# A change to a kernel

A Trainium2 kernel in raw Bass. Each change is traced through the code before it is run; then its result is given, and at the end why.

## The inputs

From the reference program:

~~~python
kernel_name = 'mk_early_fusion_d1_tok_img1024_r4_dc9029'
~~~

The reference program's inputs, by name, type and shape:

~~~text
x: float32 [32, 3, 96, 96]
txt: float32 [32, 77, 256]
L0_tok_Wp: float32 [768, 256]
L0_tok_bp: float32 [256]
L0_tok_ln1_g: float32 [768]
L0_tok_ln1_b: float32 [768]
L0_tok_ln2_g: float32 [256]
L0_tok_ln2_b: float32 [256]
L0_attn_Wq: float32 [256, 256]
L0_attn_Wk: float32 [256, 256]
L0_attn_Wv: float32 [256, 256]
L0_attn_Wproj: float32 [256, 256]
L0_attn_lq1: float32 [16]
L0_attn_lk1: float32 [16]
L0_attn_lq2: float32 [16]
L0_attn_lk2: float32 [16]
L0_ffn_w_gate: float32 [704, 256]
L0_ffn_w_up: float32 [704, 256]
L0_ffn_w_down: float32 [256, 704]
~~~

## The kernel

This version passes the check below. Parts that the changes do not touch are left out, as marked.

~~~python
import math
from contextlib import ExitStack
from functools import partial
import concourse.bass as bass
import numpy as np
from concourse import mybir
F32 = mybir.dt.float32
F32R = mybir.dt.float32r
I32 = mybir.dt.int32
ALU = mybir.AluOpType
ACT = mybir.ActivationFunctionType
AXX = mybir.AxisListType.X
P = 128
NSEQ, C_IN, HW, PATCH = 32, 3, 96, 16
SIDE = HW // PATCH
NIMG = SIDE * SIDE
NTXT = 77
T = NIMG + NTXT
D = 256
KD = D // P
PD = PATCH * PATCH * C_IN
KP = PD // P
NPATCH = NSEQ * NIMG
PT = NPATCH // P
ROWS = NSEQ * T
FT = (ROWS + P - 1) // P
LAST = ROWS - (FT - 1) * P
HX = D + 2
NH = 8
SH = 2 * NH
HD = D // SH
VD = D // NH
GS = 4
NG = SH // GS
CH = P // HD
INTER = 704
KI = (INTER + P - 1) // P
HALF = INTER // 2
# ... lines 39 to 41 left out
LN_EPS = 1e-5
RMS_EPS = float(np.finfo(np.float32).eps)
# ... lines 44 to 48 left out
def after(engine, sem, value):
    if not (isinstance(value, int) and value <= 0):
        engine.wait_ge(sem, value)
def blocks(ap, n):
    return ap.rearrange("p (b e) -> p b e", e=n)
def spread(ap, n):
    return ap.unsqueeze(2).broadcast_to([ap.shape[0], ap.shape[1], n])
def pass_wait(engine, passed):
    engine.sem_inc(passed, 1)
def newton(dve, root_made, step, i, v, r, a, b, rs):
    dve.wait_ge(root_made, i + 1)
    dve.tensor_tensor(a, r, r, ALU.mult).then_inc(step, 1)
    dve.wait_ge(step, 3 * i + 1)
    dve.scalar_tensor_tensor(b, a, -0.5, v, ALU.mult, ALU.mult).then_inc(step, 1)
    dve.wait_ge(step, 3 * i + 2)
    dve.scalar_tensor_tensor(rs, b, 1.5, r, ALU.add, ALU.mult).then_inc(step, 1)
    dve.wait_ge(step, 3 * i + 3)
def early_fusion(nc, patches, txt, wp, bp, g1, b1, g2, b2, wqkv_t, wproj_t, lambdas, wgu, wdown,
                 cos_sin, out):
    h_dram = nc.dram_tensor("h_dram", (NPATCH, D), F32).ap()
    h2_dram = nc.dram_tensor("h2_dram", (FT * P, HX), F32).ap()
    with ExitStack() as ctx:
        def local(stack, name, shape, dt=F32):
            return stack.enter_context(nc.sbuf_tensor(name, shape, dt))
        sb = partial(local, ctx)
        def sem(name):
            return ctx.enter_context(nc.semaphore(name))
        dve_passed, pool_passed = sem("dve_passed"), sem("pool_passed")
        bank4 = ctx.enter_context(nc.psum_tensor("bank4", [P, 4, 512], F32))
        bank2 = ctx.enter_context(nc.psum_tensor("bank2", [P, 2, 512], F32))
        bank_a = ctx.enter_context(nc.psum_tensor("bank_a", [P, 512], F32))
        bank_b = ctx.enter_context(nc.psum_tensor("bank_b", [P, 512], F32))
        ident = sb("ident", [P, P])
        head_rows = sb("head_rows", [P, CH])
        wqkv_hi, wqkv_lo = sb("wqkv_hi", [P, KD, 3 * D], F32R), sb("wqkv_lo", [P, KD, 3 * D], F32R)
        wproj_hi, wproj_lo = sb("wproj_hi", [P, KD, D], F32R), sb("wproj_lo", [P, KD, D], F32R)
# ... lines 85 to 87 left out
        lam = sb("lam", [P, 1])
        def split3(pe, dst, a_hi, a_lo, w_hi, w_lo, chunks):
            passes = [(a, w, k) for k in range(chunks) for a, w in ((a_hi, w_hi), (a_hi, w_lo), (a_lo, w_hi))]
            for n, (a, w, k) in enumerate(passes):
                last = pe.matmul(dst, a(k), w(k), start=(n == 0), stop=(n == len(passes) - 1))
            return last
        part = ExitStack()
        sb = partial(local, part)
# ... lines 96 to 146 left out
        with nc.Block() as block:
# ... lines 148 to 278 left out
            def _(act):
                act.preload_act_table_set("natural_log_exp_and_others")
                def root(v, log, r, s_v, s_log, s_r, i):
                    act.wait_ge(s_v, i + 1)
                    act.activation(log, v, ACT.Ln).then_inc(s_log, 1)
                    act.wait_ge(s_log, i + 1)
                    act.activation(r, log, ACT.Exp, scale=-0.5).then_inc(s_r, 1)
# ... lines 286 to 303 left out
                act.activation(wproj_hi[:], wproj_raw[:], ACT.Copy).then_inc(s_whi, 1)
                act.wait_ge(s_q, 5)
                act.activation(wf[:], wn, ACT.Copy, scale=CODE).then_inc(s_q_act, 1)
                for n, (srcs, dsts) in enumerate(wgroups):
                    act.wait_ge(s_wtr, n + 1)
                    for hi, lo, at, width, rows in dsts:
                        i = act.activation(hi, weight_ps[n % 2][0:rows, at:at + width], ACT.Copy)
                    i.then_inc(s_wev, 1)
            @block.gpsimd
            def _(pool):
                pool.memset(ident[:], 0.0).then_inc(s_ident, 1)
                pool.memset(head_rows[:], 1.0).then_inc(s_ident, 1)
                pool.wait_ge(s_ident, 2)
                pool.affine_select(out=ident[:], in_=ident[:], compare_op=ALU.not_equal, fill=1.0, base=0,
                                   pattern=[[-1, P]], channel_multiplier=1).then_inc(s_ident, 1)
                pool.affine_select(out=head_rows[:], in_=head_rows[:], compare_op=ALU.is_ge, fill=0.0, base=0,
                                   pattern=[[-HD, CH]], channel_multiplier=1).then_inc(s_ident, 1)
                pool.wait_ge(s_ident, 4)
                pool.affine_select(out=head_rows[:], in_=head_rows[:], compare_op=ALU.is_ge, fill=0.0, base=HD - 1,
                                   pattern=[[HD, CH]], channel_multiplier=-1).then_inc(s_ident, 1)
                pool.wait_ge(s_small, 16 * 10)
                def gain(i):
                    after(pool, s_y4, i)
                    pool.wait_ge(s_y2, i + 1)
                    pool.tensor_tensor(y3[:], y2[:], gb2[:, 0, :], ALU.mult).then_inc(s_y3, 1)
                    pool.wait_ge(s_y3, i + 1)
                    after(pool, s_tst, 16 * i)
                    pool.tensor_tensor(y4[:], y3[:], gb2[:, 1, :], ALU.add).then_inc(s_y4, 1)
                gain(0)
                with pool.Fori(1, PT) as i:
                    gain(i)
            @block.tensor
            def _(pe):
                pe.wait_ge(s_wp, 16)
                pe.wait_ge(s_fold, 1)
                for k in range(KP):
                    mm = pe.matmul(bias_ps, b1_wide[:, k, :], wp_sb[:, k, :], start=(k == 0), stop=(k == KP - 1))
                mm.then_inc(s_bias_mm, 1)
                pe.wait_ge(s_ident, 5)
                pe.wait_ge(s_fold, 2)
                def patch_transposes(i):
                    pe.wait_ge(s_pn, i + 1)
                    after(pe, s_pev, i)
                    for k in range(KP):
                        at = k % (KP // 2) * P
                        mm = pe.transpose(bank2[:, k // (KP // 2), at:at + P], pn[:, k * P:(k + 1) * P], ident[:])
                    mm.then_inc(s_ptr, 1)
                def project(i):
                    pe.wait_ge(s_pev, i + 1)
                    after(pe, s_y1, i)
                    for k in range(KP):
                        mm = pe.matmul(tok_ps, p_t[:, k, :], wp_sb[:, k, :], start=(k == 0), stop=(k == KP - 1))
                    mm.then_inc(s_tok, 1)
                patch_transposes(0)
                project(0)
                patch_transposes(1)
                with pe.Fori(1, PT - 1) as i:
                    project(i)
                    patch_transposes(i + 1)
                project(PT - 1)
                pe.wait_ge(s_q, 9)
                pe.wait_ge(s_pad0, 3)
                for n, (srcs, dsts) in enumerate(wgroups):
                    after(pe, s_wlo, 2 + n - 1)
                    for m, (at, w) in enumerate(srcs):
                        mm = pe.transpose(weight_ps[n % 2][:, m * P:(m + 1) * P], wn_pad[:, at:at + P], ident[:])
                    mm.then_inc(s_wtr, 1)
        part.close()
        part = ExitStack()
        sb = partial(local, part)
# ... lines 374 to 466 stand in the diff
                              q_blk[:, c, at:at + GS, :].rearrange("p s t -> p (s t)"),
# ... lines 468 to 474 stand in the diff
                        mm = pe.matmul(pv_ps[s % 2][0:T, s // 2, :], pt[0:T, s, :], v_sb[0:T, s // 2, :],
# ... lines 476 to 530 stand in the diff
                    after(act, m["pv_made"], NG * (b - 1) + g + 1)
# ... lines 532 to 588 stand in the diff
                        table = sn[:, half, :].unsqueeze(1).broadcast_to([T, 2 * SH, HD // 2])
                        pool.tensor_tensor(dst[:, :, half, :], src[:, :, 1 - half, :], table,
                                           ALU.mult).then_inc(m["qk_sin"], 1)
                def mask(b, g):
                    pool.wait_ge(m["exp_made"], NG * b + g + 1)
                    pass_wait(pool, pool_passed)
# ... lines 595 to 722 stand in the diff
        sb = partial(local, part)
        xb, rb = sb("xb", [P, HX]), sb("rb", [P, D])
        xa, x_quot, x_exp, x_small, x_sum, x_code, x_deq = (sb(f"fx_{i}", [P, D]) for i in range(7))
        x_amax, x_short, x_scale, x_inv = (sb(f"fxb_{i}", [P, NB_X]) for i in range(4))
        fx_hi, fx_lo = sb("fx_hi", [P, KD, P], F32R), sb("fx_lo", [P, KD, P], F32R)
        gate, hid, h_quot, h_exp, h_small, h_sum, h_code = (sb(f"fh_{i}", [P, INTER]) for i in range(7))
        h_deq = sb("h_deq", [P, KI * P])
        h_amax, h_short, h_scale, h_inv = (sb(f"fhb_{i}", [P, NB_H]) for i in range(4))
        fh_hi, fh_lo = sb("fh_hi", [P, KI, P], F32R), sb("fh_lo", [P, KI, P], F32R)
        res = sb("res", [P, D])
        gate_ps = bank4[:, 0:2, 0:HALF]
        up_ps = bank4[:, 2:4, 0:HALF]
        down_ps = bank_a[:, 0:D]
        fxt_ps = bank_b[:, 0:KD * P]
        names = ("x_loaded r_loaded stored x_normed x_scales x_quot x_exp x_small x_sum x_coded x_deq xt_made "
                 "xt_high xt_low gate_made up_made silu_made hidden_made h_scales h_quot h_exp h_small h_sum h_coded "
                 "h_deq ht_made ht_high ht_low down_made out_made pad_zeroed")
        f = {n: sem("f_" + n) for n in names.split()}
        def ffn_pipeline(engine, steps):
            steps(-1)
            steps(0)
            with engine.Fori(1, FT - 1) as t:
                steps(t)
            steps(FT - 1)
            steps(FT)
        with nc.Block() as block:
            @block.sync
            def _(sp):
                def load(t):
                    after(sp, f["x_normed"], t)
                    sp.dma_start(xb[:], h2_dram[bass.ds(t * P, P), :]).then_inc(f["x_loaded"], 16)
                def load_residual(t):
                    after(sp, f["out_made"], t)
                    sp.dma_start(rb[:], h2_dram[bass.ds(t * P, P), 0:D]).then_inc(f["r_loaded"], 16)
                def store(t, rows):
                    sp.wait_ge(f["out_made"], t + 1)
                    sp.dma_start(out[bass.ds(t * P, rows), :], res[0:rows, :]).then_inc(f["stored"], 16)
                load(0)
                load(1)
                load_residual(0)
                load(2)
                with sp.Fori(3, FT) as t:
                    load(t)
                    store(t - 3, P)
                    load_residual(t - 2)
                for t in range(FT - 3, FT):
                    store(t, P if t < FT - 1 else LAST)
                    if t < FT - 1:
                        load_residual(t + 1)
                sp.wait_ge(f["stored"], 16 * FT)
            @block.vector
            def _(dve):
                dve.memset(h_deq[:, INTER:KI * P], 0.0).then_inc(f["pad_zeroed"], 1)
                def scales(i, src, amax, short, scale, inv, made, used):
                    dve.tensor_reduce(amax[:], blocks(src[:], BLK), AXX, ALU.max,
                                      apply_absolute_value=True).then_inc(f[made], 1)
                    dve.wait_ge(f[made], 4 * i + 1)
                    dve.tensor_scalar(short[:], amax[:], SHORT / 6.0, MIN_SCALE, ALU.mult, ALU.max).then_inc(f[made], 1)
                    after(dve, f[used], i)
                    dve.tensor_scalar(scale[:], amax[:], -1.0 / (6.0 * CODE), -MIN_SCALE / CODE,
                                      ALU.mult, ALU.min).then_inc(f[made], 1)
                    dve.wait_ge(f[made], 4 * i + 2)
                    dve.reciprocal(inv[:], short[:]).then_inc(f[made], 1)
                def codes(i, quot, exp, small, total, code, s_quot, s_exp, s_small, s_sum, s_coded, used):
# ... lines 787 to 791 left out
                    dve.scalar_tensor_tensor(total[:], exp[:], 1.5, small[:], ALU.max, ALU.add).then_inc(f[s_sum], 1)
# ... lines 793 to 824 left out
                def x_low(t):
                    dve.wait_ge(f["xt_high"], t + 1)
                    dve.tensor_tensor(fx_lo[:].rearrange("p k n -> p (k n)"), fxt_ps,
                                      fx_hi[:].bitcast(F32).rearrange("p k n -> p (k n)"), ALU.subtract).then_inc(f["xt_low"], 1)
                def steps(t):
                    if has(t, -1, FT - 2):
                        x_norm(t + 1)
                    if has(t, 0, FT - 1):
                        hidden(t)
                    if has(t, 1, FT):
                        h_low(t - 1)
                    if has(t, 0, FT - 1):
                        codes(t, h_quot, h_exp, h_small, h_sum, h_code, "h_quot", "h_exp", "h_small", "h_sum", "h_coded", "h_deq")
                    if has(t, 1, FT):
                        add_residual(t - 1)
                    if has(t, -1, FT - 2):
                        x_low(t + 1)
                ffn_pipeline(dve, steps)
            @block.gpsimd
            def _(pool):
# ... lines 845 to 859 left out
                def steps(t):
                    if has(t, -1, FT - 2):
                        x_dequantise(t + 1)
                    if has(t, 0, FT - 1):
                        h_quotient(t)
                        h_dequantise(t)
                ffn_pipeline(pool, steps)
            @block.scalar
            def _(act):
# ... lines 869 to 886 left out
                def x_high(t):
                    act.wait_ge(f["xt_made"], t + 1)
                    after(act, f["up_made"], t)
                    act.activation(fx_hi[:].rearrange("p k n -> p (k n)"), fxt_ps, ACT.Copy).then_inc(f["xt_high"], 1)
                def steps(t):
                    if has(t, -1, FT - 2):
                        x_shrink(t + 1)
                    if has(t, 0, FT - 1):
                        silu(t)
                    if has(t, 1, FT):
                        h_high(t - 1)
                    if has(t, 0, FT - 1):
                        h_shrink(t)
                    if has(t, -1, FT - 2):
                        x_high(t + 1)
                ffn_pipeline(act, steps)
            @block.tensor
            def _(pe):
                def gate_up(t):
                    pe.wait_ge(f["xt_low"], t + 1)
                    after(pe, f["silu_made"], t)
                    hi, lo = (lambda k: fx_hi[:, k, :]), (lambda k: fx_lo[:, k, :])
                    for n in range(4):
# ... lines 910 to 912 left out
                        mm = split3(pe, bank4[:, n, 0:HALF], hi, lo, lambda k: wgu_hi[:, k, cols],
# ... lines 914 to 917 left out
                def h_transposes(t):
                    pe.wait_ge(f["h_deq"], t + 1)
                    after(pe, f["ht_low"], t)
                    for k in range(KI):
                        mm = pe.transpose(bank2[:, k // 4, k % 4 * P:(k % 4 + 1) * P], h_deq[:, k * P:(k + 1) * P], ident[:])
# ... lines 923 to 928 left out
                def x_transposes(t):
                    pe.wait_ge(f["x_deq"], t + 1)
                    after(pe, f["xt_low"], t)
                    for k in range(KD):
                        mm = pe.transpose(fxt_ps[:, k * P:(k + 1) * P], x_deq[:, k * P:(k + 1) * P], ident[:])
                    mm.then_inc(f["xt_made"], 1)
                def steps(t):
                    if has(t, 0, FT - 1):
                        gate_up(t)
                    if has(t, 1, FT):
                        h_transposes(t - 1)
                        down(t - 1)
                    if has(t, -1, FT - 2):
                        x_transposes(t + 1)
# ... lines 943 to 976 left out
~~~

## The check

Each version is built for the chip and then run in the instruction-level simulator with its race detector on. The run must end, and the outputs must be finite and agree with the reference within bounds. A version can fail by a data race, a semaphore race, a deadlock, NaN or inf, wrong values, a read of memory that it has not written, or a refusal by the build. The simulator fills memory that was never written with NaN and refuses most reads of bytes that still belong to an earlier tile.

## Change 1, to the kernel above

~~~diff
--- before.py
+++ after.py
@@ -374,93 +374,97 @@
         hx = sb("hx", [P, D])
         hr = sb("hr", [P, D])
         xn = sb("xn", [P, D])
-        xt_hi, xt_lo = sb("xt_hi", [P, KD, T], F32R), sb("xt_lo", [P, KD, T], F32R)
+        xo_hi, xo_lo = sb("xo_hi", [P, 2 * KD, T], F32R), sb("xo_lo", [P, 2 * KD, T], F32R)
         sq = sb("sq", [P, 2 * D])
-        ssq, vq, rq, nqa, nqb, rsq = (sb(f"qk_{i}", [P, 2 * SH]) for i in range(6))
+        ssq = sb("ssq", [P, 2 * SH])
+        NV = 2 + NH + 2 * SH
+        var, root, root_a, root_b, rstd = (sb(f"var_{i}", [P, NV]) for i in range(5))
+        HEADS, QK = slice(2, 2 + NH), slice(2 + NH, NV)
+        moments = sb("moments", [P, 2, 2])
+        st_in, st_out = sb("st_in", [P, 6]), sb("st_out", [P, 6])
         qkn, qkc, qks, qkr = (sb(f"rope_{i}", [P, 2 * D]) for i in range(4))
         k_t = sb("k_t", [P, KD, T])
         q_blk = sb("q_blk", [P, KD, CH, T])
+        v_next = sb("v_next", [P, D])
         v_sb = sb("v_sb", [P, NH, VD + 1])
         pt = sb("pt", [P, SH, T])
-        s0, rs_1, ratio, eps0 = (sb(f"sum_{i}", [P, NH]) for i in range(4))
+        s0, rs_1, ratio, eps0, ssz = (sb(f"sum_{i}", [P, NH]) for i in range(5))
         w1, z, z2, o = (sb(f"mix_{i}", [P, D]) for i in range(4))
-        ssz, vz, rz, nza, nzb, rsz = (sb(f"hn_{i}", [P, NH]) for i in range(6))
-        ot_hi, ot_lo = sb("ot_hi", [P, KD, T], F32R), sb("ot_lo", [P, KD, T], F32R)
         h2 = sb("h2", [P, HX])
-        st3, ag3, v3, r3, n3a, n3b, rs3 = (sb(f"t3_{i}", [P, n]) for i, n in enumerate((6, 2, 1, 1, 1, 1, 1)))
-        st4, ag4, v4, r4, n4a, n4b = (sb(f"t4_{i}", [P, n]) for i, n in enumerate((6, 2, 1, 1, 1, 1)))
-        mix_ps = bank_a
+        xo_ps = bank_a[:, 0:4 * T].rearrange("p (c t) -> p c t", c=4)
+        proj_ps = bank_a[0:T, 0:D]
         qkt_ps = bank_b[:, 0:4 * T].rearrange("p (c t) -> p c t", c=4)
         qk_ps = bank4[:, 0, :]
         v_ps = bank4[:, 1, 0:D]
         sc_ps = [bank4[:, 2 + i, 0:GS * T] for i in range(2)]
         pv_ps = [bank2[:, i, 0:NH * (VD + 1)].rearrange("p (h d) -> p h d", h=NH) for i in range(2)]
-        names = ("hx_loaded hr_loaded h2_stored ln_stats ln_var ln_log ln_root ln_newton ln_applied "
-                 "xt_made xt_high xt_low qk_made v_made qk_squared qk_sums qk_var qk_log qk_root qk_newton "
-                 "qk_scaled qk_cos qk_sin qk_roped qkt_made kt_copied q_blocked v_copied scores_made "
-                 "exp_made masked pv_made mix_step z_sums z_squared z_var z_log z_root z_newton o_made ot_made "
-                 "ot_high ot_low proj_made h2_added out_stats out_var out_log out_root out_newton h2_ready ones_set")
+        names = ("hx_loaded hr_loaded h2_stored ln_stats out_stats variances root_log root_made newton ln_applied "
+                 "xo_made xo_high xo_low qk_made v_made qk_squared qk_sums qk_var "
+                 "qk_scaled qk_cos qk_sin qk_roped qkt_made kt_copied q_blocked v_staged v_moved scores_made "
+                 "exp_made masked pv_made mix_step z_sums z_squared z_var o_made proj_made h2_added h2_ready ones_set")
         m = {n: sem("a_" + n) for n in names.split()}
+        FIRST, LAST_STEP = -3, NSEQ + 2
         def pipeline(engine, steps):
-            steps(-1)
-            steps(0)
-            steps(1)
-            with engine.Fori(2, NSEQ - 2) as b:
+            for b in range(FIRST, 4):
                 steps(b)
-            steps(NSEQ - 2)
-            steps(NSEQ - 1)
-            steps(NSEQ)
+            with engine.Fori(4, NSEQ - 3) as b:
+                steps(b)
+            for b in range(NSEQ - 3, LAST_STEP + 1):
+                steps(b)
+        def has_roots(b):
+            return has(b, FIRST + 1, LAST_STEP)
         def has(b, lo, hi):
             return not isinstance(b, int) or lo <= b <= hi
+        def seq(b, n):
+            return has(b, -n, NSEQ - 1 - n)
+        def xo_chunks(b):
+            return slice(0 if seq(b, 2) else KD, 2 * KD if seq(b, -2) else KD)
         with nc.Block() as block:
             @block.sync
             def _(sp):
-                def load_x(b):
-                    after(sp, m["ln_applied"], b)
-                    sp.dma_start(hx[0:NIMG, :], h_dram[bass.ds(b * NIMG, NIMG), :]).then_inc(m["hx_loaded"], 16)
-                    sp.dma_start(hx[NIMG:T, :], txt[bass.ds(b * NTXT, NTXT), :]).then_inc(m["hx_loaded"], 16)
-                def load_residual(b):
-                    after(sp, m["h2_added"], b)
-                    sp.dma_start(hr[0:NIMG, :], h_dram[bass.ds(b * NIMG, NIMG), :]).then_inc(m["hr_loaded"], 16)
-                    sp.dma_start(hr[NIMG:T, :], txt[bass.ds(b * NTXT, NTXT), :]).then_inc(m["hr_loaded"], 16)
-                def store(b):
-                    sp.wait_ge(m["h2_ready"], b + 1)
-                    sp.dma_start(h2_dram[bass.ds(b * T, T - 1), :], h2[0:T - 1, :]).then_inc(m["h2_stored"], 16)
-                    sp.dma_start(h2_dram[bass.ds(b * T + T - 1, 1), :], h2[T - 1:T, :]).then_inc(m["h2_stored"], 16)
-                load_x(0)
-                load_x(1)
-                load_residual(0)
-                load_x(2)
-                with sp.Fori(3, NSEQ) as b:
-                    load_x(b)
-                    store(b - 3)
-                    load_residual(b - 2)
-                for b in range(NSEQ - 3, NSEQ):
-                    store(b)
-                    if b < NSEQ - 1:
-                        load_residual(b + 1)
+                def load_rows(dst, b, loaded):
+                    sp.dma_start(dst[0:NIMG, :], h_dram[bass.ds(b * NIMG, NIMG), :]).then_inc(loaded, 16)
+                    sp.dma_start(dst[NIMG:T, :], txt[bass.ds(b * NTXT, NTXT), :]).then_inc(loaded, 16)
+                def steps(b):
+                    if seq(b, -3):
+                        sp.wait_ge(m["h2_ready"], b - 2)
+                        sp.dma_start(h2_dram[bass.ds((b - 3) * T, T - 1), :], h2[0:T - 1, :]).then_inc(m["h2_stored"], 16)
+                        sp.dma_start(h2_dram[bass.ds((b - 3) * T + T - 1, 1), :], h2[T - 1:T, :]).then_inc(m["h2_stored"], 16)
+                    if seq(b, 3):
+                        after(sp, m["ln_applied"], b + 3)
+                        load_rows(hx, b + 3, m["hx_loaded"])
+                    if seq(b, -1):
+                        after(sp, m["h2_added"], b - 1)
+                        load_rows(hr, b - 1, m["hr_loaded"])
+                pipeline(sp, steps)
                 sp.wait_ge(m["h2_stored"], 32 * NSEQ)
             @block.tensor
             def _(pe):
-                def qkv(b):
-                    pe.wait_ge(m["ln_applied"], b + 1)
+                def transposes(b):
                     after(pe, m["h2_added"], b - 2)
-                    for k in range(KD):
-                        mm = pe.transpose(mix_ps[:, k * T:(k + 1) * T], xn[0:T, k * P:(k + 1) * P], ident[0:T, 0:T])
-                    mm.then_inc(m["xt_made"], 1)
-                    pe.wait_ge(m["xt_low"], b + 1)
-                    pe.wait_ge(m["xt_high"], b + 1)
-                    after(pe, m["qk_scaled"], b)
-                    hi, lo = (lambda k: xt_hi[:, k, :]), (lambda k: xt_lo[:, k, :])
-                    split3(pe, qk_ps[0:T, :], hi, lo, lambda k: wqkv_hi[:, k, 0:2 * D],
+                    if seq(b, 2):
+                        pe.wait_ge(m["ln_applied"], b + 3)
+                        for k in range(KD):
+                            mm = pe.transpose(xo_ps[:, k, :], xn[0:T, k * P:(k + 1) * P], ident[0:T, 0:T])
+                    if seq(b, -2):
+                        pe.wait_ge(m["o_made"], b - 1)
+                        for k in range(KD):
+                            mm = pe.transpose(xo_ps[:, KD + k, :], o[0:T, k * P:(k + 1) * P], ident[0:T, 0:T])
+                    mm.then_inc(m["xo_made"], 1)
+                x_hi, x_lo = (lambda k: xo_hi[:, k, :]), (lambda k: xo_lo[:, k, :])
+                o_hi, o_lo = (lambda k: xo_hi[:, KD + k, :]), (lambda k: xo_lo[:, KD + k, :])
+                def qk(b):
+                    pe.wait_ge(m["xo_low"], b + 3)
+                    after(pe, m["qk_scaled"], b + 2)
+                    split3(pe, qk_ps[0:T, :], x_hi, x_lo, lambda k: wqkv_hi[:, k, 0:2 * D],
                            lambda k: wqkv_lo[:, k, 0:2 * D], KD).then_inc(m["qk_made"], 1)
-                    after(pe, m["v_copied"], b)
-                    split3(pe, v_ps[0:T, :], hi, lo, lambda k: wqkv_hi[:, k, 2 * D:3 * D],
+                def v(b):
+                    after(pe, m["v_staged"], b + 2)
+                    split3(pe, v_ps[0:T, :], x_hi, x_lo, lambda k: wqkv_hi[:, k, 2 * D:3 * D],
                            lambda k: wqkv_lo[:, k, 2 * D:3 * D], KD).then_inc(m["v_made"], 1)
                 def scores(b, g):
                     if g == 0:
-                        pe.wait_ge(m["q_blocked"], 2 * b + 2)
-                        pe.wait_ge(m["kt_copied"], b + 1)
+                        pe.wait_ge(m["q_blocked"], b + 1)
                     after(pe, m["exp_made"], NG * b + g - 1)
                     c, at = g // 2, g % 2 * GS
                     pe.matmul(sc_ps[g % 2][0:T, :], k_t[:, c, :],
@@ -468,7 +472,7 @@
                               start=True, stop=True).then_inc(m["scores_made"], 1)
                 def pv(b, g):
                     if g == 0:
-                        pe.wait_ge(m["v_copied"], b + 1)
+                        pe.wait_ge(m["v_moved"], b + 1)
                         after(pe, m["mix_step"], 5 * b)
                     pe.wait_ge(m["masked"], NG * b + g + 1)
                     for s in range(GS * g, GS * (g + 1)):
@@ -476,55 +480,61 @@
                                        start=True, stop=True, skip_group_check=True)
                     mm.then_inc(m["pv_made"], 1)
                 def project(b):
-                    pe.wait_ge(m["o_made"], b + 1)
-                    for k in range(KD):
-                        mm = pe.transpose(mix_ps[:, k * T:(k + 1) * T], o[0:T, k * P:(k + 1) * P], ident[0:T, 0:T])
-                    mm.then_inc(m["ot_made"], 1)
-                    pe.wait_ge(m["ot_low"], b + 1)
-                    split3(pe, mix_ps[0:T, 0:D], lambda k: ot_hi[:, k, :], lambda k: ot_lo[:, k, :],
-                           lambda k: wproj_hi[:, k, :], lambda k: wproj_lo[:, k, :], KD).then_inc(m["proj_made"], 1)
+                    pe.wait_ge(m["xo_low"], b + 3)
+                    split3(pe, proj_ps, o_hi, o_lo, lambda k: wproj_hi[:, k, :],
+                           lambda k: wproj_lo[:, k, :], KD).then_inc(m["proj_made"], 1)
                 def qk_transposes(b):
-                    pe.wait_ge(m["qk_roped"], b + 1)
-                    after(pe, m["q_blocked"], 2 * b)
+                    pe.wait_ge(m["qk_roped"], b + 2)
+                    after(pe, m["q_blocked"], b + 1)
                     for c in range(4):
                         mm = pe.transpose(qkt_ps[:, c, :], qkr[0:T, c * P:(c + 1) * P], ident[0:T, 0:T])
                     mm.then_inc(m["qkt_made"], 1)
                 def steps(b):
-                    if has(b, -1, NSEQ - 2):
-                        qkv(b + 1)
-                    if has(b, 0, NSEQ - 1):
+                    if seq(b, 2) or seq(b, -2):
+                        transposes(b)
+                    if seq(b, 0):
                         scores(b, 0)
                         scores(b, 1)
+                    if seq(b, 2):
+                        qk(b)
+                    if seq(b, 0):
+                        scores(b, 2)
+                        scores(b, 3)
+                    if seq(b, -2):
+                        project(b)
+                    if seq(b, 0):
                         pv(b, 0)
-                    if has(b, 1, NSEQ):
-                        project(b - 1)
-                    if has(b, 0, NSEQ - 1):
-                        scores(b, 2)
                         pv(b, 1)
-                        scores(b, 3)
+                    if seq(b, 1):
+                        qk_transposes(b)
+                    if seq(b, 2):
+                        v(b)
+                    if seq(b, 0):
                         pv(b, 2)
                         pv(b, 3)
-                    if has(b, -1, NSEQ - 2):
-                        qk_transposes(b + 1)
                 pipeline(pe, steps)
             @block.scalar
             def _(act):
                 act.preload_act_table_set("natural_log_exp_and_others")
-                def root(v, r, var, log, made, b):
-                    act.wait_ge(m[var], b + 1)
-                    act.activation(r, v, ACT.Ln).then_inc(m[log], 1)
-                    act.wait_ge(m[log], b + 1)
-                    act.activation(r, r, ACT.Exp, scale=-0.5).then_inc(m[made], 1)
-                def ln_root(b):
-                    root(v3[0:T], r3[0:T], "ln_var", "ln_log", "ln_root", b)
-                def x_high(b):
-                    act.wait_ge(m["xt_made"], b + 1)
-                    after(act, m["v_made"], b)
-                    act.activation(xt_hi[:].rearrange("p k t -> p (k t)"), mix_ps[:, 0:KD * T],
-                                   ACT.Copy).then_inc(m["xt_high"], 1)
+                def roots(b):
+                    act.wait_ge(m["variances"], b + 3)
+                    if seq(b, 1):
+                        act.wait_ge(m["qk_var"], b + 2)
+                    if seq(b, -2):
+                        act.wait_ge(m["z_var"], b - 1)
+                    act.activation(root[0:T], var[0:T], ACT.Ln).then_inc(m["root_log"], 1)
+                    act.wait_ge(m["root_log"], b + 3)
+                    act.activation(root[0:T], root[0:T], ACT.Exp, scale=-0.5).then_inc(m["root_made"], 1)
+                def xo_high(b):
+                    act.wait_ge(m["xo_made"], b + 3)
+                    if seq(b, 1):
+                        after(act, m["v_made"], b + 2)
+                    after(act, m["proj_made"], b - 2)
+                    c = xo_chunks(b)
+                    act.activation(xo_hi[:, c, :], xo_ps[:, c, :], ACT.Copy).then_inc(m["xo_high"], 1)
                 def squares(b):
-                    act.wait_ge(m["qk_made"], b + 1)
-                    after(act, m["qk_sums"], b)
+                    act.wait_ge(m["qk_made"], b + 3)
+                    after(act, m["qk_sums"], b + 2)
                     act.activation(sq[0:T, :], qk_ps[0:T, :], ACT.Square).then_inc(m["qk_squared"], 1)
                 def exps(b, g):
                     act.wait_ge(m["scores_made"], NG * b + g + 1)
@@ -532,57 +542,52 @@
                     act.activation(pt[0:T, GS * g:GS * (g + 1), :].rearrange("p s t -> p (s t)"),
                                    sc_ps[g % 2][0:T, :], ACT.Exp, scale=1.0 / math.sqrt(HD)).then_inc(m["exp_made"], 1)
                 def k_copy(b):
-                    act.wait_ge(m["qkt_made"], b + 1)
-                    after(act, m["scores_made"], NG * b)
+                    act.wait_ge(m["qkt_made"], b + 2)
+                    after(act, m["scores_made"], NG * (b + 1))
                     act.activation(k_t[:], qkt_ps[:, 2:4, :], ACT.Copy).then_inc(m["kt_copied"], 1)
-                def v_copy(b):
-                    act.wait_ge(m["v_made"], b + 1)
-                    after(act, m["pv_made"], NG * b)
-                    if isinstance(b, int) and b == 0:
-                        act.wait_ge(m["ones_set"], 1)
-                    act.activation(v_sb[0:T, :, 0:VD], v_ps[0:T, :].rearrange("p (h d) -> p h d", h=NH),
-                                   ACT.Copy).then_inc(m["v_copied"], 1)
+                def q_blocks(b):
+                    for s in range(CH):
+                        i = act.activation(q_blk[:, :, s, :], qkt_ps[:, 0:KD, :], ACT.Copy, scale=head_rows[:, s:s + 1])
+                    i.then_inc(m["q_blocked"], 1)
+                def v_stage(b):
+                    act.wait_ge(m["v_made"], b + 2)
+                    after(act, m["v_moved"], b + 1)
+                    act.activation(v_next[0:T, :], v_ps[0:T, :], ACT.Copy).then_inc(m["v_staged"], 1)
                 def z_square(b):
-                    act.wait_ge(m["mix_step"], 5 * b + 5)
+                    act.wait_ge(m["mix_step"], 5 * b)
                     act.activation(z2[0:T, :], z[0:T, :], ACT.Square).then_inc(m["z_squared"], 1)
-                def o_high(b):
-                    act.wait_ge(m["ot_made"], b + 1)
-                    after(act, m["proj_made"], b)
-                    act.activation(ot_hi[:].rearrange("p k t -> p (k t)"), mix_ps[:, 0:KD * T],
-                                   ACT.Copy).then_inc(m["ot_high"], 1)
                 def steps(b):
-                    if has(b, -1, NSEQ - 2):
-                        x_high(b + 1)
-                    if has(b, 1, NSEQ):
-                        z_square(b - 1)
-                        root(vz[0:T], rz[0:T], "z_var", "z_log", "z_root", b - 1)
-                    if has(b, -1, NSEQ - 2):
-                        squares(b + 1)
-                    if has(b, 0, NSEQ - 1):
+                    if has_roots(b):
+                        roots(b)
+                    if seq(b, 2) or seq(b, -2):
+                        xo_high(b)
+                    if seq(b, 1):
+                        v_stage(b)
+                    if seq(b, 0):
                         exps(b, 0)
                         exps(b, 1)
-                    if has(b, -1, NSEQ - 2):
-                        root(vq[0:T], rq[0:T], "qk_var", "qk_log", "qk_root", b + 1)
-                    if has(b, 1, NSEQ):
-                        o_high(b - 1)
-                    if has(b, 0, NSEQ - 1):
+                    if seq(b, 2):
+                        squares(b)
+                    if seq(b, 0):
                         exps(b, 2)
                         exps(b, 3)
-                    if has(b, 1, NSEQ):
-                        root(v4[0:T], r4[0:T], "out_var", "out_log", "out_root", b - 1)
-                    if has(b, -2, NSEQ - 3):
-                        ln_root(b + 2)
-                    if has(b, -1, NSEQ - 2):
-                        k_copy(b + 1)
-                        v_copy(b + 1)
-                ln_root(0)
+                    if seq(b, -1):
+                        z_square(b)
+                    if seq(b, 1):
+                        k_copy(b)
+                        q_blocks(b)
                 pipeline(act, steps)
             @block.gpsimd
             def _(pool):
                 sn = trig[0:T, 1, :].rearrange("p (two d) -> p two d", two=2)
+                def join_moments(b):
+                    pool.wait_ge(m["newton"], 3 * b + 9)
+                    pass_wait(pool, pool_passed)
+                    pool.tensor_copy(h2[0:T, D:D + 1], moments[0:T, 1, 0:1])
+                    pool.tensor_copy(h2[0:T, D + 1:D + 2], rstd[0:T, 1:2]).then_inc(m["h2_ready"], 1)
                 def sines(b):
-                    pool.wait_ge(m["qk_scaled"], b + 1)
-                    after(pool, m["qk_roped"], b)
+                    pool.wait_ge(m["qk_scaled"], b + 2)
+                    after(pool, m["qk_roped"], b + 1)
                     src = qkn[0:T, :].rearrange("p (h two d) -> p h two d", two=2, d=HD // 2)
                     dst = qks[0:T, :].rearrange("p (h two d) -> p h two d", two=2, d=HD // 2)
                     for half in range(2):
@@ -595,128 +600,146 @@
                     grp = pt[0:T, GS * g:GS * (g + 1), :]
                     pool.affine_select(out=grp, in_=grp, compare_op=ALU.is_ge, fill=0.0, base=0,
                                        pattern=[[0, GS], [1, T]], channel_multiplier=-1).then_inc(m["masked"], 1)
+                def v_move(b):
+                    pool.wait_ge(m["v_staged"], b + 2)
+                    after(pool, m["pv_made"], NG * (b + 1))
+                    if isinstance(b, int) and b == -1:
+                        pool.wait_ge(m["ones_set"], 3)
+                    pass_wait(pool, pool_passed)
+                    pool.tensor_copy(v_sb[0:T, :, 0:VD], blocks(v_next[0:T, :], VD)).then_inc(m["v_moved"], 1)
                 def steps(b):
-                    if has(b, 0, NSEQ - 1):
-                        mask(b, 0)
-                        mask(b, 1)
-                    if has(b, -1, NSEQ - 2):
-                        sines(b + 1)
-                    if has(b, 0, NSEQ - 1):
-                        mask(b, 2)
-                        mask(b, 3)
+                    if seq(b, -3):
+                        join_moments(b)
+                    if seq(b, 1):
+                        sines(b)
+                    if seq(b, 0):
+                        for g in range(NG):
+                            mask(b, g)
+                    if seq(b, 1):
+                        v_move(b)
                 pipeline(pool, steps)
             @block.vector
             def _(dve):
                 dve.memset(v_sb[:, :, VD:VD + 1], 1.0).then_inc(m["ones_set"], 1)
-                dve.wait_ge(m["ones_set"], 1)
-                def ln_stats(b):
-                    dve.wait_ge(m["hx_loaded"], 32 * b + 32)
-                    dve.bn_stats(st3[0:T], hx[0:T, :]).then_inc(m["ln_stats"], 1)
-                    dve.wait_ge(m["ln_stats"], 2 * b + 1)
-                    pass_wait(dve, dve_passed)
-                    dve.bn_aggr(ag3[0:T], st3[0:T]).then_inc(m["ln_stats"], 1)
-                    dve.wait_ge(m["ln_stats"], 2 * b + 2)
-                    dve.tensor_scalar(v3[0:T], ag3[0:T, 1:2], LN_EPS, None, ALU.add).then_inc(m["ln_var"], 1)
+                dve.memset(var[:], 1.0).then_inc(m["ones_set"], 1)
+                dve.memset(moments[:], 1.0).then_inc(m["ones_set"], 1)
+                dve.wait_ge(m["ones_set"], 3)
+                def newton_step(b):
+                    dve.wait_ge(m["root_made"], b + 3)
+                    dve.tensor_tensor(root_a[0:T], root[0:T], root[0:T], ALU.mult).then_inc(m["newton"], 1)
+                    dve.wait_ge(m["newton"], 3 * b + 7)
+                    dve.scalar_tensor_tensor(root_b[0:T], root_a[0:T], -0.5, var[0:T], ALU.mult, ALU.mult).then_inc(m["newton"], 1)
+                    dve.wait_ge(m["newton"], 3 * b + 8)
+                    dve.scalar_tensor_tensor(rstd[0:T], root_b[0:T], 1.5, root[0:T], ALU.add, ALU.mult).then_inc(m["newton"], 1)
+                    dve.wait_ge(m["newton"], 3 * b + 9)
                 def ln_apply(b):
-                    newton(dve, m["ln_root"], m["ln_newton"], b, v3[0:T], r3[0:T], n3a[0:T], n3b[0:T], rs3[0:T])
-                    after(dve, m["xt_made"], b)
-                    dve.tensor_scalar(xn[0:T, :], hx[0:T, :], ag3[0:T, 0:1], rs3[0:T], ALU.subtract,
+                    dve.tensor_scalar(xn[0:T, :], hx[0:T, :], moments[0:T, 0, 0:1], rstd[0:T, 0:1], ALU.subtract,
                                       ALU.mult).then_inc(m["ln_applied"], 1)
-                def x_low(b):
-                    dve.wait_ge(m["xt_high"], b + 1)
-                    dve.tensor_tensor(xt_lo[:].rearrange("p k t -> p (k t)"), mix_ps[:, 0:KD * T],
-                                      xt_hi[:].bitcast(F32).rearrange("p k t -> p (k t)"),
-                                      ALU.subtract).then_inc(m["xt_low"], 1)
-                def mix(b):
-                    dve.wait_ge(m["pv_made"], NG * b + NG)
-                    dve.reciprocal(rs_1[0:T, :], pv_ps[1][0:T, :, VD]).then_inc(m["mix_step"], 1)
-                    dve.tensor_copy(s0[0:T, :], pv_ps[0][0:T, :, VD]).then_inc(m["mix_step"], 1)
-                    dve.wait_ge(m["mix_step"], 5 * b + 2)
-                    dve.scalar_tensor_tensor(ratio[0:T, :], s0[0:T, :], lam[0:T, :], rs_1[0:T, :], ALU.mult,
-                                             ALU.mult).then_inc(m["mix_step"], 1)
-                    dve.wait_ge(m["mix_step"], 5 * b + 3)
-                    dve.tensor_tensor(blocks(w1[0:T, :], VD), pv_ps[1][0:T, :, 0:VD], spread(ratio[0:T, :], VD),
-                                      ALU.mult).then_inc(m["mix_step"], 1)
-                    dve.wait_ge(m["mix_step"], 5 * b + 4)
-                    dve.tensor_tensor(blocks(z[0:T, :], VD), pv_ps[0][0:T, :, 0:VD], blocks(w1[0:T, :], VD),
-                                      ALU.subtract).then_inc(m["mix_step"], 1)
-                def head_norm(b):
-                    dve.scalar_tensor_tensor(eps0[0:T, :], s0[0:T, :], LN_EPS, s0[0:T, :], ALU.mult,
-                                             ALU.mult).then_inc(m["z_sums"], 1)
-                    dve.wait_ge(m["z_squared"], b + 1)
-                    dve.tensor_reduce(ssz[0:T, :], blocks(z2[0:T, :], VD), AXX, ALU.add).then_inc(m["z_sums"], 1)
-                    dve.wait_ge(m["z_sums"], 2 * b + 2)
-                    dve.scalar_tensor_tensor(vz[0:T, :], ssz[0:T, :], 1.0 / VD, eps0[0:T, :], ALU.mult,
-                                             ALU.add).then_inc(m["z_var"], 1)
-                    newton(dve, m["z_root"], m["z_newton"], b, vz[0:T, :], rz[0:T, :], nza[0:T, :], nzb[0:T, :], rsz[0:T, :])
+                def o_apply(b):
                     dve.scalar_tensor_tensor(blocks(o[0:T, :], VD), blocks(z[0:T, :], VD), 1.0 - LAMBDA_INIT,
-                                             spread(rsz[0:T, :], VD), ALU.mult, ALU.mult).then_inc(m["o_made"], 1)
-                def qk_norm(b):
-                    dve.wait_ge(m["qk_squared"], b + 1)
-                    dve.tensor_reduce(ssq[0:T, :], blocks(sq[0:T, :], HD), AXX, ALU.add).then_inc(m["qk_sums"], 1)
-                    dve.wait_ge(m["qk_sums"], b + 1)
-                    dve.tensor_scalar(vq[0:T, :], ssq[0:T, :], 1.0 / HD, RMS_EPS, ALU.mult, ALU.add).then_inc(m["qk_var"], 1)
-                def rope(b):
-                    newton(dve, m["qk_root"], m["qk_newton"], b, vq[0:T, :], rq[0:T, :], nqa[0:T, :], nqb[0:T, :], rsq[0:T, :])
-                    dve.tensor_tensor(blocks(qkn[0:T, :], HD), blocks(qk_ps[0:T, :], HD), spread(rsq[0:T, :], HD),
+                                             spread(rstd[0:T, HEADS], VD), ALU.mult, ALU.mult).then_inc(m["o_made"], 1)
+                def scale_qk(b):
+                    dve.tensor_tensor(blocks(qkn[0:T, :], HD), blocks(qk_ps[0:T, :], HD), spread(rstd[0:T, QK], HD),
                                       ALU.mult).then_inc(m["qk_scaled"], 1)
-                    dve.wait_ge(m["qk_scaled"], b + 1)
+                def cosines(b):
+                    dve.wait_ge(m["qk_scaled"], b + 2)
                     dve.tensor_tensor(blocks(qkc[0:T, :], HD), blocks(qkn[0:T, :], HD),
                                       trig[0:T, 0, :].unsqueeze(1).broadcast_to([T, 2 * SH, HD]),
                                       ALU.mult).then_inc(m["qk_cos"], 1)
                 def rope_sum(b):
-                    dve.wait_ge(m["qk_cos"], b + 1)
-                    dve.wait_ge(m["qk_sin"], 2 * b + 2)
-                    after(dve, m["qkt_made"], b)
+                    dve.wait_ge(m["qk_cos"], b + 2)
+                    dve.wait_ge(m["qk_sin"], 2 * b + 4)
+                    after(dve, m["qkt_made"], b + 1)
                     dve.tensor_tensor(qkr[0:T, :], qkc[0:T, :], qks[0:T, :], ALU.add).then_inc(m["qk_roped"], 1)
-                def q_blocks(b):
-                    dve.wait_ge(m["kt_copied"], b + 1)
-                    for c in range(KD):
-                        dve.tensor_tensor(q_blk[:, c, :, :], qkt_ps[:, c, :].unsqueeze(1).broadcast_to([P, CH, T]),
-                                          spread(head_rows[:, :], T), ALU.mult).then_inc(m["q_blocked"], 1)
-                def o_low(b):
-                    dve.wait_ge(m["ot_high"], b + 1)
-                    dve.tensor_tensor(ot_lo[:].rearrange("p k t -> p (k t)"), mix_ps[:, 0:KD * T],
-                                      ot_hi[:].bitcast(F32).rearrange("p k t -> p (k t)"),
-                                      ALU.subtract).then_inc(m["ot_low"], 1)
+                def xo_low(b):
+                    dve.wait_ge(m["xo_high"], b + 3)
+                    c = xo_chunks(b)
+                    dve.tensor_tensor(xo_lo[:, c, :], xo_ps[:, c, :], xo_hi[:, c, :].bitcast(F32),
+                                      ALU.subtract).then_inc(m["xo_low"], 1)
+                def mix(b):
+                    dve.wait_ge(m["pv_made"], NG * b)
+                    dve.reciprocal(rs_1[0:T, :], pv_ps[1][0:T, :, VD]).then_inc(m["mix_step"], 1)
+                    dve.tensor_copy(s0[0:T, :], pv_ps[0][0:T, :, VD]).then_inc(m["mix_step"], 1)
+                    dve.wait_ge(m["mix_step"], 5 * b - 3)
+                    dve.scalar_tensor_tensor(ratio[0:T, :], s0[0:T, :], lam[0:T, :], rs_1[0:T, :], ALU.mult,
+                                             ALU.mult).then_inc(m["mix_step"], 1)
+                    dve.scalar_tensor_tensor(eps0[0:T, :], s0[0:T, :], LN_EPS, s0[0:T, :], ALU.mult,
+                                             ALU.mult).then_inc(m["z_sums"], 1)
+                    dve.wait_ge(m["mix_step"], 5 * b - 2)
+                    dve.tensor_tensor(blocks(w1[0:T, :], VD), pv_ps[1][0:T, :, 0:VD], spread(ratio[0:T, :], VD),
+                                      ALU.mult).then_inc(m["mix_step"], 1)
+                    dve.wait_ge(m["mix_step"], 5 * b - 1)
+                    dve.tensor_tensor(blocks(z[0:T, :], VD), pv_ps[0][0:T, :, 0:VD], blocks(w1[0:T, :], VD),
+                                      ALU.subtract).then_inc(m["mix_step"], 1)
+                def z_sums(b):
+                    dve.wait_ge(m["z_squared"], b)
+                    dve.tensor_reduce(ssz[0:T, :], blocks(z2[0:T, :], VD), AXX, ALU.add).then_inc(m["z_sums"], 1)
+                def z_var(b):
+                    dve.wait_ge(m["z_sums"], 2 * b)
+                    dve.scalar_tensor_tensor(var[0:T, HEADS], ssz[0:T, :], 1.0 / VD, eps0[0:T, :], ALU.mult,
+                                             ALU.add).then_inc(m["z_var"], 1)
+                def qk_sums(b):
+                    dve.wait_ge(m["qk_squared"], b + 3)
+                    dve.tensor_reduce(ssq[0:T, :], blocks(sq[0:T, :], HD), AXX, ALU.add).then_inc(m["qk_sums"], 1)
+                def qk_var(b):
+                    dve.wait_ge(m["qk_sums"], b + 3)
+                    dve.tensor_scalar(var[0:T, QK], ssq[0:T, :], 1.0 / HD, RMS_EPS, ALU.mult, ALU.add).then_inc(m["qk_var"], 1)
                 def residual(b):
-                    dve.wait_ge(m["proj_made"], b + 1)
-                    dve.wait_ge(m["hr_loaded"], 32 * b + 32)
-                    after(dve, m["h2_stored"], 32 * b)
-                    dve.tensor_tensor(h2[0:T, 0:D], mix_ps[0:T, 0:D], hr[0:T, :], ALU.add).then_inc(m["h2_added"], 1)
-                    dve.wait_ge(m["h2_added"], b + 1)
-                    dve.bn_stats(st4[0:T], h2[0:T, 0:D]).then_inc(m["out_stats"], 1)
-                    dve.wait_ge(m["out_stats"], 2 * b + 1)
-                    pass_wait(dve, dve_passed)
-                    dve.bn_aggr(ag4[0:T], st4[0:T]).then_inc(m["out_stats"], 1)
-                    dve.wait_ge(m["out_stats"], 2 * b + 2)
-                    dve.tensor_scalar(v4[0:T], ag4[0:T, 1:2], LN_EPS, None, ALU.add).then_inc(m["out_var"], 1)
-                def out_scale(b):
-                    newton(dve, m["out_root"], m["out_newton"], b, v4[0:T], r4[0:T], n4a[0:T], n4b[0:T], h2[0:T, D + 1:D + 2])
-                    dve.tensor_copy(h2[0:T, D:D + 1], ag4[0:T, 0:1]).then_inc(m["h2_ready"], 1)
+                    dve.wait_ge(m["proj_made"], b - 1)
+                    dve.wait_ge(m["hr_loaded"], 32 * b - 32)
+                    after(dve, m["h2_stored"], 32 * b - 64)
+                    dve.tensor_tensor(h2[0:T, 0:D], proj_ps, hr[0:T, :], ALU.add).then_inc(m["h2_added"], 1)
+                def out_sums(b):
+                    dve.wait_ge(m["h2_added"], b - 1)
+                    dve.bn_stats(st_out[0:T], h2[0:T, 0:D]).then_inc(m["out_stats"], 1)
+                def ln_sums(b):
+                    dve.wait_ge(m["hx_loaded"], 32 * b + 128)
+                    dve.bn_stats(st_in[0:T], hx[0:T, :]).then_inc(m["ln_stats"], 1)
+                def variances(b):
+                    if seq(b, 3):
+                        dve.wait_ge(m["ln_stats"], 2 * b + 7)
+                        pass_wait(dve, dve_passed)
+                        dve.bn_aggr(moments[0:T, 0, :], st_in[0:T]).then_inc(m["ln_stats"], 1)
+                    if seq(b, -2):
+                        dve.wait_ge(m["out_stats"], 2 * b - 3)
+                        pass_wait(dve, dve_passed)
+                        dve.bn_aggr(moments[0:T, 1, :], st_out[0:T]).then_inc(m["out_stats"], 1)
+                        dve.wait_ge(m["out_stats"], 2 * b - 2)
+                    if seq(b, 3):
+                        dve.wait_ge(m["ln_stats"], 2 * b + 8)
+                    dve.tensor_scalar(var[0:T, 0:2], moments[0:T, :, 1], LN_EPS, None, ALU.add).then_inc(m["variances"], 1)
                 def steps(b):
-                    if has(b, -1, NSEQ - 2):
-                        x_low(b + 1)
-                    if has(b, 1, NSEQ):
-                        mix(b - 1)
-                        head_norm(b - 1)
-                    if has(b, -1, NSEQ - 2):
-                        qk_norm(b + 1)
-                        rope(b + 1)
-                        rope_sum(b + 1)
-                    if has(b, 1, NSEQ):
-                        o_low(b - 1)
-                        residual(b - 1)
-                    if has(b, -2, NSEQ - 3):
-                        ln_stats(b + 2)
-                    if has(b, 1, NSEQ):
-                        out_scale(b - 1)
-                    if has(b, -2, NSEQ - 3):
-                        ln_apply(b + 2)
-                    if has(b, -1, NSEQ - 2):
-                        q_blocks(b + 1)
-                ln_stats(0)
-                ln_apply(0)
+                    if has_roots(b):
+                        newton_step(b)
+                    if seq(b, 2):
+                        ln_apply(b)
+                    if seq(b, -2):
+                        o_apply(b)
+                    if seq(b, 1):
+                        scale_qk(b)
+                        cosines(b)
+                    if seq(b, 2) or seq(b, -2):
+                        xo_low(b)
+                    if seq(b, -1):
+                        mix(b)
+                    if seq(b, 1):
+                        rope_sum(b)
+                    if seq(b, 2):
+                        qk_sums(b)
+                    if seq(b, -2):
+                        residual(b)
+                    if seq(b, -1):
+                        z_sums(b)
+                    if seq(b, 3):
+                        ln_sums(b)
+                    if seq(b, 2):
+                        qk_var(b)
+                    if seq(b, -2):
+                        out_sums(b)
+                    if seq(b, -1):
+                        z_var(b)
+                    if has(b, FIRST, LAST_STEP - 1):
+                        variances(b)
                 pipeline(dve, steps)
         part.close()
         part = ExitStack()
~~~

### Trace

1. The hunks, in diff order.
 - Buffers: `xo_hi`/`xo_lo` [P,4,T] replace the xt and ot pairs. `var`, `root`, `root_a`, `root_b` and `rstd` [P,42] replace the four small root sets. `moments`, `st_in`, `st_out` and `v_next` are new.
 - PSUM: `xo_ps` and `proj_ps` share bank_a.
 - Skeleton: `pipeline` runs steps -3..34, with Fori over 4..28; `seq(b, n)` gates most stages.
 - SP: store, hx load and hr load in one step.
 - PE: joint transposes, then `qk`, `v`, `project`, reordered.
 - ACT: one `roots`, `xo_high`, `q_blocks` moved from DVE, `v_stage`.
 - Pool: `join_moments` and `v_move`.
 - DVE: one `newton_step`; every variance goes into `var`; three memsets.

2. Shapes. T=113, so `xo_ps` takes 452 of bank_a's 512 fp32. NV=2+8+32=42. `HEADS` is 8 wide, matching NH; `QK` is 32 wide, matching `ssq`. The xo pair equals the two removed pairs in bytes, and `v_next` adds 1 KiB.

3. Loop bounds. In Fori, `seq` is always true. The tightest gates are `seq(b,3)`, -3..28, and `seq(b,-3)`, 3..34. Both contain 4..28, and the unrolled 29..34 resolve as integers.

4. Can `roots` read `var` before it is filled? `variances(b)` brings its count to b+4, and `roots(b)` waits b+3, hence step b-1. `roots(-2)` waits 1, met by `variances(-3)`. `qk_var(b)` reaches b+3, and the wait b+2 names step b-1. `z_var(b)` reaches b, and the wait b-1 names step b-1. The final `roots(34)` wants 37, and `variances(33)` gives 37. Columns not yet filled hold 1.0 from `dve.memset(var[:], 1.0)`, and `moments` is also 1.0; DVE waits `ones_set` 3 first. Neither NaN nor an unwritten read arises here.

5. Can `var`, `root` or `rstd` be overwritten early? DVE writes `var` in step b only after `newton_step(b)` waited `root_made` b+3, which follows the Ln. ACT rewrites `root` in step b+1 after `variances(b)`, which DVE issues after waiting `newton` 3b+9. At b=-2 that is 3, exactly three increments. These hold.

6. Pool reads `moments[...,1,0:1]` and `rstd[...,1:2]` in `join_moments(b)`. What stops `variances(b)` or `newton_step(b+1)` from overwriting them? `residual(b)` waits `h2_stored` 32b-64. A store in step b brings that count to 32(b-2), the same number, and that store waits `h2_ready` b-2, the join of step b. Thus `residual(b)` is ordered after the join, and both overwriters follow it on DVE. At b=34 no later writer exists. In the other direction, the join's write of h2 columns D and D+1 follows `newton` of step b, so it follows `residual(b-1)`, which waited store b-1. The first join copy has no increment; each Pool core takes its queue in order, and both copies touch the same partitions, so the second's completion covers it.

7. `xn` lost its `after(dve, m["xt_made"], b)`. Is `ln_apply(b)` still behind the transposes of b-1? `xo_low(b-1)` on DVE waited `xo_high`, and that waited `xo_made` b+2. Since DVE reaches `ln_apply(b)` later, the old `xn` and `o` have been consumed.

8. bank_a. `transposes(b)` waits `h2_added` b-2, which is `residual(b-1)`; the previous `xo_low` was waited by `qk(b-1)` or `project(b-1)` on PE. `project(b)` overwrites `xo_ps` columns 0..255 only after `xo_low` b+3, with both engines' reads finished. `residual(b)` waits `proj_made` b-1. No two engines meet in the bank; the Trainium skill makes such a meeting a hardware error, so this matters.

9. xo SBUF. `xo_high(b)` waits `v_made` b+2 and `proj_made` b-2, the last readers of both halves in step b-1 (`qk(b-1)` precedes `v(b-1)` on PE, whose matmuls the skill says complete in order). At b=30 the `v_made` wait is 32, the total. At 31..33 only the o chunks are touched. `xo_chunks` gives 0:2, 0:4 and 2:4 for early, middle and late steps.

10. The qk path. `scale_qk(b)` count is b+2; `qk(b)` waits it before overwriting bank 0. `squares` of step b-1 also precedes it through `qk_sums`, `qk_var` and the root. `sines(b)` waits b+2; `rope_sum` waits `qk_sin` 2b+4, first 2 at b=-1. `qk_transposes(b)` waits `q_blocked` b+1, the copies of b-1. `k_copy(b)` waits `scores_made` 4(b+1), every score reading the old `k_t` and `q_blk`. `scores` dropped its `kt_copied` wait; the copy precedes `q_blocks` on ACT's strict FIFO, so `q_blocked` covers it.

11. Is `q_blocks` legal and correct? It is an ACTIVATE Copy from PSUM into SBUF with a [128,1] scale; the skill allows scale as a per-partition pointer. `head_rows[:, s:s+1]` is 0 or 1, the same product DVE formed. `head_rows` was completed in the first Block.

12. V. `v(b)` makes sequence b+2, `v_stage(b)` and `v_move(b)` handle b+1, and `pv(b+1)` uses it. `v_move` waits `pv_made` 4(b+1) and, at -1, `ones_set` 3. `pv(b,0)` waits `v_moved` b+1, which is move b-1. `v_stage` waits `v_moved` b+1 before reusing `v_next`.

13. Mix. Each step adds 5: the waits 5b-3, 5b-2 and 5b-1 fall after two, three and four increments. `z_square(b)` waits 5b; `z_sums` waits b; `z_var` waits 2b. `pv(b,0)` waits 5b before overwriting bank2. `eps0` reads `s0` after the 5b-3 wait.

14. DMA counts. hx: sequence n waits `ln_applied` n, and `ln_sums` waits 32(b+3)+32. hr: index b-1 waits `residual(b)`; `residual` waits 32b-32. One load pair is outstanding on each semaphore, so full multiples are unambiguous.

15. A cycle? In a middle step PE transposes need `ln_apply` and `o_apply`, which need only `newton`. `qk` needs `scale_qk` and `xo_low`, both ahead of DVE's waits on `squares` and `project`. `residual` needs `project`, which follows scores 2 and 3 and needs exps 0 and 1; `squares` stands between exps and needs only `qk`. ACT's end waits `qk_transposes`, which needs `rope_sum` and pv 0 and 1, whose masks follow `sines`. `v` needs `v_stage`, issued early on ACT. Pool's `v_move` needs pv 3, after `v`. No edge returns.

16. Forecast. Nothing traced fails. The riskiest access is Pool's read of `moments` and `rstd`, closed by `after(dve, m["h2_stored"], 32 * b - 64)`. Some doubt remains over the pointer scale on Copy and the unsignalled first join copy. The version is expected to pass.

Verdict before the run: it passes the check (chance of passing: 84 in 100).

### Result

The version passed the check.

## Why change 1 passed

A near version failed with a data race:

~~~text
RaceCondition: Single-core race (core 0)
READ(h2) without proper synchronization with prior op WRITE(h2) which is Pool instruction #54, but this READ is only synchronized with Pool instructions through #53. The current op is SDMA packets on HWDGE queue of SP (qSPDynamicHW) engines 0,1,2,3,4,5,6,7,8,9,10,11,12,13,14,15 (#50 on engine 0).
Prior Instruction I-1680 :  PL TensorCopy out=[dt.float32@h2_set+257:[[258, 113], [1, 1]]] in=[dt.float32@var_4_set+1:[[42, 113], [1, 1]]]  update:S[a_h2_ready]++1
[cut]
~~~

From that version to this one:

~~~diff
--- before.py
+++ after.py
@@ -518,6 +518,5 @@
                 act.preload_act_table_set("natural_log_exp_and_others")
                 def roots(b):
-                    if True:
-                        act.wait_ge(m["variances"], b + 3)
+                    act.wait_ge(m["variances"], b + 3)
                     if seq(b, 1):
                         act.wait_ge(m["qk_var"], b + 2)
@@ -529,5 +528,6 @@
                 def xo_high(b):
                     act.wait_ge(m["xo_made"], b + 3)
-                    after(act, m["v_made"], b + 2)
+                    if seq(b, 1):
+                        after(act, m["v_made"], b + 2)
                     after(act, m["proj_made"], b - 2)
                     c = xo_chunks(b)
@@ -583,5 +583,6 @@
                 def join_moments(b):
                     pool.wait_ge(m["newton"], 3 * b + 9)
-                    pool.tensor_copy(h2[0:T, D:D + 1], moments[0:T, 1, 0:1]).then_inc(m["h2_ready"], 1)
+                    pass_wait(pool, pool_passed)
+                    pool.tensor_copy(h2[0:T, D:D + 1], moments[0:T, 1, 0:1])
                     pool.tensor_copy(h2[0:T, D + 1:D + 2], rstd[0:T, 1:2]).then_inc(m["h2_ready"], 1)
                 def sines(b):
@@ -605,4 +606,5 @@
                     if isinstance(b, int) and b == -1:
                         pool.wait_ge(m["ones_set"], 3)
+                    pass_wait(pool, pool_passed)
                     pool.tensor_copy(v_sb[0:T, :, 0:VD], blocks(v_next[0:T, :], VD)).then_inc(m["v_moved"], 1)
                 def steps(b):
~~~

The weakest point is the store of `h2`: its last two columns come from Pool, as two copies, while SP waits on one count, `sp.wait_ge(m["h2_ready"], b - 2)`. The first join runs at b=3, so that wait is 1 there and rises by 1 a step. It means "both copies done" only if a join adds exactly 1, and adds it on its last copy. The final form does so: the `moments` copy has no increment, and only the `rstd` copy carries `.then_inc(m["h2_ready"], 1)`.

The near version put an increment on both copies, so each join added 2. At b=3 the first copy alone met the wait, and the DMA could read column D+1 too early. The message names that write: a Pool TensorCopy at `h2_set+257` from `var_4_set+1`, that is, `rstd[0:T, 1:2]`. "Through #53" is likely the first copy.

The deciding rule, a wait count must be one that cannot be met before the last write, comes from the code and the message. That the last copy covers the first rests on a skill page: each Q7 core is FIFO, and both copies use partitions 0 to 112.

The near version also had a hang, not run: `xo_high(31)` would wait `v_made` 33 of 32. `if seq(b, 1):` removes it.

On a chip. No chip run of this version is shown, and a pass in the simulator leaves that open.

The trace in hindsight. Step 6 decided it: one join per step gives `h2_ready` b-2, the store then gives `h2_stored` 32b-64, and `residual(b)` holds back the overwriters; the step also noted that the first copy carries no increment. Recounted, first join b=3 gives 1, and store b gives 32(b-2). Step 9 closed the other place where the near version was wrong: the `v_made` wait is 32 at b=30 and absent at 31 to 33.

The pass settles, for the build and the simulator, both doubts of step 16: the pointer scale on Copy and the unsignalled first copy. The purpose of `pass_wait` was not examined; only its `sem_inc` is printed.

To carry over. When one buffer is filled by several instructions before a DMA reads it, count the increments per trip against the wait, and check that the count cannot be met before the last of those writes.
